# A change to a kernel

A Trainium2 kernel in raw Bass. Each change is traced through the code before it is run; then its result is given, and at the end why.

## The inputs

From the reference program:

~~~python
kernel_name = 'mk_xattn_ffn_d4_seqx_r8_7ae67a'
~~~

The reference program's inputs, by name, type and shape:

~~~text
x: float32 [8, 256, 128]
ctx_1024: float32 [8, 256, 128]
fside_BxSxS2_0: float32 [8, 256, 256]
mask_BxSxS2_bk0: bool [8, 256, 256]
mask_Bx1xSxS2_ik1: int32 [8, 1, 256, 256]
mask_Bx1xSxS2_if1: int32 [8, 1, 256, 256]
L0_xattn_position_bias: float32 [16, 256, 256]
L0_xattn_Wq: float32 [1024, 128]
L0_xattn_Wk: float32 [1024, 128]
L0_xattn_Wv: float32 [1024, 128]
L0_xattn_Wo: float32 [128, 1024]
L0_ffn_keys: float32 [16, 128]
L0_ffn_w1: float32 [16, 512, 128]
L0_ffn_b1: float32 [16, 512]
L0_ffn_w2: float32 [16, 128, 512]
L0_ffn_b2: float32 [16, 128]
L0_ffn_rw: float32 [16, 128]
L0_ffn_rb: float32 [16]
L1_xattn_Wq: float32 [128, 128]
L1_xattn_bq: float32 [128]
L1_xattn_Wk: float32 [128, 128]
L1_xattn_bk: float32 [128]
L1_xattn_Wv: float32 [128, 128]
L1_xattn_bv: float32 [128]
L1_xattn_Wo: float32 [128, 128]
L1_xattn_bo: float32 [128]
L1_ffn_gate_w: float32 [8, 128]
L1_ffn_lb_bias: float32 [8]
L1_ffn_expert_gate_w: float32 [8, 64, 128]
L1_ffn_expert_up_w: float32 [8, 64, 128]
L1_ffn_expert_down_w: float32 [8, 128, 64]
L1_ffn_shared_gate_w: float32 [128, 128]
L1_ffn_shared_up_w: float32 [128, 128]
L1_ffn_shared_down_w: float32 [128, 128]
L2_ffn_gate_w: float32 [16, 128]
L2_ffn_w1: float32 [16, 64, 128]
L2_ffn_w2: float32 [16, 128, 64]
L2_ffn_sfc1: float32 [256, 128]
L2_ffn_sfc2: float32 [256, 128]
L2_ffn_sfc3: float32 [128, 256]
L3_xattn_Wq: float32 [128, 128]
L3_xattn_bq: float32 [128]
L3_xattn_Wk: float32 [128, 128]
L3_xattn_bk: float32 [128]
L3_xattn_Wv: float32 [128, 128]
L3_xattn_bv: float32 [128]
L3_xattn_Wo: float32 [128, 128]
L3_xattn_bo: float32 [128]
L3_ffn_fast_b: float32 [16, 16]
L3_ffn_w_fc: float32 [512, 128]
L3_ffn_w_proj: float32 [128, 512]
L3_ffn_u: float32 [512, 16]
L3_ffn_v: float32 [16, 128]
L3_ffn_gate: float32 []
~~~

## The kernel

This version passes the check below. Parts that the changes do not touch are left out, as marked.

~~~python
from contextlib import ExitStack
import numpy as np
import concourse.bass as bass
from concourse import mybir
F32 = mybir.dt.float32
F16 = mybir.dt.float16
BF16 = mybir.dt.bfloat16
I32 = mybir.dt.int32
U32 = mybir.dt.uint32
U8 = mybir.dt.uint8
ALU = mybir.AluOpType
ACT = mybir.ActivationFunctionType
AX = mybir.AxisListType
P = 128
B = 8
S = 256
SB = S // P
D = 128
TILES = B * SB
CHUNK = 512
CT = CHUNK // P
CHUNKS = B * S // CHUNK
H = 16
HG = 4
GROUPS = H // HG
DH0 = 64
DH = D // H
PAIRS = H // 2
# ... lines 29 to 31 left out
EMAX = 16
# ... lines 33 to 35 left out
LIFT = 10 * float(np.log(2.0))
EPS = 1e-5
ROUND = 1.5 * 2.0 ** 23
def shape_constants():
    pos = np.arange(S, dtype=np.float64)
    base = (np.arange(0, DH, 2) + 0.4 * DH) / (1.4 * DH)
    scale = base[None, :] ** (pos / 512.0)[:, None]
    freq = 1.0 / 10000.0 ** (np.arange(DH // 2) / (DH // 2))
    angle = pos[:, None] * freq[None, :]
    gamma = 1.0 - np.exp(np.linspace(np.log(1 / 32), np.log(1 / 512), H))
    sign = np.tile([-1.0, 1.0], DH // 2)
    turn = []
    for s, g in ((scale, gamma[None, :] ** pos[:, None]), (1 / scale, gamma[None, :] ** -pos[:, None])):
        for f in (np.cos(angle), np.sin(angle)):
            row = np.repeat(f * s, 2, axis=-1)
            if f[0, 0] == 0.0:
                row = row * sign
            turn.append((g[:, :, None] * row[:, None, :]).reshape(S, D))
    turn = np.stack(turn).reshape(4, SB, P, D).transpose(2, 0, 1, 3)
# ... lines 55 to 62 stand in the diff
    drop = np.broadcast_to(drop[:, :, None], (P, HG, P))
    at = np.broadcast_to(np.arange(EMAX, dtype=float), (P, EMAX))
    return {
        "c_eye": np.eye(P), "c_turn": turn, "c_split": split, "c_causal": causal, "c_own": own,
        "c_block": block, "c_expert": expert.astype(float), "c_at": at,
        "c_drop": drop,
    }
class Chain:
    def __init__(self, eng, sem):
        self.eng, self.sem, self.base, self.n = eng, sem, 0, 0
    def step(self, ins):
        ins.then_inc(self.sem, 1)
        self.n += 1
        return self
    def settle(self):
        self.eng.wait_ge(self.sem, self.base + self.n)
    def turn(self, i, per):
        self.start, self.per = self.base + self.n, per
        self.base, self.n = i * per + self.start, 0
    def turned(self, turns):
        assert self.n == self.per, (self.n, self.per)
        self.base, self.n = self.start + turns * self.per, 0
def wait(eng, sem, value):
    if isinstance(value, int) and value <= 0:
        return
    eng.wait_ge(sem, value)
def wait_alone(eng, sem, value, step):
    eng.wait_ge(sem, value)
    eng.sem_inc(step, 1)
class Seq:
    def __init__(self, i, p):
        self.i, self.p, self.b = i, p, i * 2 + p
    def move(self, n):
        return Seq(self.i + (self.p + n) // 2, (self.p + n) % 2) if n else self
def build(nc, io, out, upto=99):
    ctx = ExitStack()
# ... lines 99 to 105 stand in the diff
        def take(shape, dt=F32):
            n = int(np.prod(shape))
            words = -(-n * mybir.dt.size(dt) // 32) * 8
            assert top[0] + words <= width, (top[0], words)
            flat = sbuf[:, top[0]:top[0] + words]
            top[0] += words
            flat = (flat if dt == F32 else flat.bitcast(dt))[:, 0:n]
            if len(shape) == 2:
                flat = flat.rearrange("p (a b) -> p a b", b=shape[1])
            if len(shape) == 3:
                flat = flat.rearrange("p (a b c) -> p a b c", b=shape[1], c=shape[2])
            return flat
        x = take([TILES, D])
        xn_t = take([B * S])
        eye = take([P])
        eye16 = take([P], BF16)
        ones = take([P])
        drop = take([HG, P], BF16)
        split = take([2])
        half = take([TILES])
        phases = top[0]
        drop32 = take([HG, P])
        top[0] = 36800
        far = {}
        for name, shape in (
            ("keys_t", [EMAX]), ("rw_t", [EMAX]), ("rb", [EMAX]), ("b2", [D]), ("at", [EMAX]),
            ("wq1", [HG, P]), ("wk1", [HG, P]), ("wv1", [D]), ("wo1", [D]), ("bq1", [HG]), ("bk1", [HG]),
            ("bv1", [D]), ("bo1", [D]),
            ("gate1", [E1]), ("lb1", [E1]), ("wg1", [5, P]), ("wu1", [5, P]), ("wd1", [5, D]), ("expert", [EMAX // 2, P]),
            ("gate2", [E2]), ("wg2", [10, P]), ("wu2", [2, P]), ("wd2", [10, D]),
# ... lines 136 to 142 stand in the diff
        const_in = sem("const_in")
        far_in = sem("far_in")
        w0_in = sem("w0_in")
        biast_in = [sem(f"biast_in{g}") for g in range(GROUPS)]
        biasq_in = [sem(f"biasq_in{g}") for g in range(GROUPS)]
        eyes_ready = sem("eyes_ready")
        sp_step = sem("sp_step")
        far_loads = [0]
        FAR_LOADS = len(far)
        x_done = sem("x_done")
        x_steps = [0]
        nonlocal_x = [0]
        programs = {"sync": [], "gpsimd": [], "scalar": [], "vector": [], "tensor": []}
        dve_chain = sem("dve_chain")
        chains = {}
        def dve(eng):
            if "v" not in chains:
                chains["v"] = Chain(eng, dve_chain)
            return chains["v"]
        def start_sync(sp):
            sp.dma_start(x, io["x"]).then_inc(x_in, 16)
            sp.dma_start(eye, io["c_eye"]).then_inc(const_in, 16)
            sp.dma_start(split, io["c_split"]).then_inc(const_in, 16)
            sp.dma_start(drop32, io["c_drop"]).then_inc(const_in, 16)
        def start_vector(v):
# ... lines 168 to 171 left out
            v.tensor_copy(eye16, eye).then_inc(eyes_ready, 1)
        programs["sync"].append(start_sync)
        programs["vector"].append(start_vector)
        def far_sync(sp):
            wait(sp, x_done, nonlocal_x[0])
            for name, tile in far.items():
                src = io[name]
                rows = src.shape[0]
                if name in ("rb", "lb1"):
                    src = src.partition_broadcast(P) if len(src.shape) == 1 else src.to_broadcast(list(tile.shape))
                    rows = P
                sp.dma_start(tile[0:rows], src).then_inc(far_in, 16)
# ... lines 184 to 198 left out
        xn = take([TILES, D])
# ... lines 200 to 222 left out
        def norm(kind, need_t=True):
# ... lines 224 to 226 left out
            def vector(v):
                c = dve(v)
                v.wait_ge(x_in, 16)
                wait(v, x_done, at_x)
                if n == 0:
                    v.memset(half, -0.5).then_inc(nrm_dve, 1)
# ... lines 233 to 238 left out
                v.tensor_scalar(var, mv[:, :, 1], EPS, None, ALU.add).then_inc(nrm_dve, 1)
# ... lines 240 to 245 left out
            def pool(g):
                g.wait_ge(nrm_dve, n + 2)
                g.tensor_tensor(rstd, var, half, ALU.pow).then_inc(nrm_rstd, 1)
# ... lines 249 to 258 left out
            def scalar(act):
                for k in range(CHUNKS):
                    act.wait_ge(nrm_turned, CHUNKS * nt + k + 1)
                    act.activation(xn_t[:, k * CHUNK:(k + 1) * CHUNK], bank[k % 2][:, :], ACT.Copy).then_inc(nrm_xt, 1)
# ... lines 263 to 270 left out
        def gate(layer):
            E = (E0, E1, E2)[layer]
# ... lines 273 to 287 left out
            def vector(v):
                c = dve(v)
                if layer == 0:
# ... lines 291 to 294 left out
                    v.wait_ge(g_psum, base["psum"] + 1)
# ... lines 296 to 299 left out
                got = bank[2][:, 0:TILES * E].rearrange("p (t e) -> p t e", e=E)
                v.wait_ge(g_psum, base["psum"] + (1 if layer else 2))
# ... lines 302 to 304 left out
                elif layer == 1:
                    c.step(v.tensor_tensor(L, got, far["lb1"].unsqueeze(1).to_broadcast([P, TILES, E]), ALU.add))
                    c.settle()
                    v.tensor_scalar(hit[:, :, 0:E], L, -1.0, None, ALU.mult).then_inc(g_val, 1)
# ... lines 309 to 334 left out
                G, C, Hh, Hw = gates[:, :, 0:E], chosen[:, :, 0:E], hit[:, :, 0:E], hitw[:, :, 0:E]
                slots = far["at"][:, 0:E].unsqueeze(1).to_broadcast([P, TILES, E])
                for k in range(K):
                    first = k == 0
# ... lines 339 to 345 left out
                if layer == 1:
                    v.tensor_reduce(sums[:, 0:E], G.rearrange("p t e -> p e t"), AX.X, ALU.add)
                    v.tensor_reduce(sums[:, E:2 * E], C.rearrange("p t e -> p e t"), AX.X, ALU.add).then_inc(g_ready, 2)
                    v.wait_ge(g_psum, base["psum"] + 2)
# ... lines 350 to 358 left out
                if layer == 0:
                    for k in range(CHUNKS):
                        v.wait_ge(g_psum, base["psum"] + 3 + k)
                        xs = x[:, CT * k:CT * k + CT, :]
                        v.tensor_tensor(xs, xs, bank[k][:, :].rearrange("p (t d) -> p t d", d=D), ALU.add)\
                         .then_inc(x_done, 1)
            def scalar(act):
# ... lines 366 to 370 left out
                for k in range(CHUNKS):
                    act.wait_ge(g_turned, base["turned"] + k + 1)
                    act.activation(gates_t[0:E, k * CHUNK:(k + 1) * CHUNK], bank[4 + k][0:E, :], ACT.Copy)\
                       .then_inc(g_t, 1)
            def tensor(pe):
# ... lines 376 to 386 left out
                pe.wait_ge(g_ready, base["ready"] + (2 if layer == 1 else 1))
# ... lines 388 to 396 left out
                if layer == 0:
                    for k in range(CHUNKS):
                        pe.wait_ge(g_t, base["turned"] + k + 1)
# ... lines 400 to 408 left out
        SCORES_AHEAD = 7
        MIX_BEHIND = 3
        PROJECT_AT = {12: list(range(12)), 5: [1, 3, 5, 7, 11]}
        OUT_AT = {12: [3, 4, 6, 7, 8], 5: [3, 4]}
        MASKS_AT = [1, 13]
        def plan(first, last, jobs):
            project_at, out_at = PROJECT_AT[jobs], OUT_AT[jobs]
            for n in range(H):
                g, j = divmod(n, HG)
                ahead = divmod(n + SCORES_AHEAD, H)
# ... lines 419 to 462 left out
        def walk(eng, steps, jobs, chain=None):
# ... lines 464 to 478 left out
        def attention(layer, need_t):
            wide = layer == 0
            masked = layer < 3
# ... lines 482 to 504 left out
            x0 = x_steps[0]
# ... lines 506 to 530 left out
            else:
# ... lines 532 to 534 left out
                spread = take([2, S], F16)
# ... lines 536 to 550 left out
            VS = hd + 2
            val = [take([SB, 2, H * VS], F16) for _ in range(2)]
            OT = PAIRS // 2 if wide else 1
            S_BANK, W_BANK, O_BANK, PR, TR = (0, 1), (2, 3), (4, 5), 6, 7
            JOBS = 12 if wide else 5
            QK_JOBS = 8 if wide else 4
# ... lines 557 to 638 left out
            def pool(g):
                if wide:
                    for k in range(GROUPS):
                        g.dma_start(bias_q[:, HG * k:HG * k + HG, :], io["bias0_q"][:, HG * k:HG * k + HG, :])\
                         .then_inc(biasq_in[k], 16)
                else:
                    g.wait_ge(x_done, x0)
                for p in range(2):
                    if not wide:
                        g.memset(qs[p], 0.0)
                    g.memset(val[p], 0.0).then_inc(s["vready"], 1)
                g.wait_ge(s["vready"], 2)
                for p in range(2):
                    g.memset(val[p][:, :, 0, :].rearrange("p t (h c) -> p t h c", c=VS)[:, :, :, hd:hd + 1], 1.0)\
                     .then_inc(s["vready"], 1)
                def split_(g_, q, k, _):
                    g_.wait_ge(s["evacuated"], q.b * JOBS + k + 1)
                    to, _ = part_tiles(q, k)
                    g_.tensor_tensor(to[1], like(x32[:, k % 2, :], to[1]), to[0], ALU.subtract).then_inc(s["halved"], 1)
                def weigh(g_, q, g, j):
                    g_.wait_ge(s["exps"], head(q, g, j) * 2 + 2)
                    g_.tensor_tensor(p_low[:, j, :], exps[:, j, :], p_high[:, j, :], ALU.subtract)\
                      .then_inc(s["probs"], 1)
                steps = {"weigh": weigh}
                if wide:
                    steps["split"] = split_
                walk(g, steps, JOBS)
            def tensor(pe):
# ... lines 667 to 697 left out
                def scores(pe, q, g, j):
                    n = head(q, g, j)
                    wait(pe, s["maxed"], n - 1)
                    if g == 0 and j == 0:
                        if wide:
                            pe.wait_ge(s["evacuated"], q.b * JOBS + QK_JOBS)
                        else:
                            pe.wait_ge(s["halved"], q.b * JOBS + QK_JOBS + AHEAD)
                        if masked:
                            pe.wait_ge(s["masks"], q.b * 2 + 1)
                    sc = bank[S_BANK[j % 2]]
                    if wide:
                        if isinstance(q.b, int) and q.b == 0 and j == 0:
                            pe.wait_ge(biasq_in[g], 16)
                        r, t = 64 * (j % 2), 2 * g + j // 2
                        pe.matmul(sc[:, :], eye16, bias_q[:, HG * g + j, :], start=True, stop=False, skip_group_check=True)
                        pe.matmul(sc[:, :], eye16, add_q[q.p], start=False, stop=False, skip_group_check=True)
                        for m in range(SB):
                            last = pe.matmul(sc[:, m * S:(m + 1) * S], qh[q.p][r:r + DH0, t, m * P:(m + 1) * P],
                                             kh[q.p][r:r + DH0, t, :], start=False, stop=m == 1, skip_group_check=True)
                    else:
                        if masked:
                            pe.matmul(sc[:, :], eye16, add_q[q.p], start=True, stop=False, skip_group_check=True)
                        for m in range(SB):
                            last = pe.matmul(sc[:, m * S:(m + 1) * S], qs[q.p][:, g, j, m * P:(m + 1) * P],
                                             ks[q.p][:, g, :], start=not masked, stop=True,
                                             skip_group_check=masked)
                    last.then_inc(s["scored"], 1)
# ... lines 726 to 761 left out
                def mix(pe, q, g, j):
                    n = head(q, g, j)
                    pe.wait_ge(s["probs"], n + 1)
                    h = HG * g + j
                    if h == 0:
                        pe.wait_ge(s["halved"], q.b * JOBS + JOBS + AHEAD)
                    if wide:
                        if j % 2 == 0:
                            wait(pe, s["gathered"], q.b * PAIRS + h // 2 - 1)
                        o, first, base = bank[O_BANK[(h // 2) % 2]], j % 2 == 0, (j % 2) * SB
                    else:
                        if h == 0:
                            wait(pe, s["gathered"], q.b)
                        o, first, base = bank[O_BANK[q.p]], h == 0, 0
                    vh, vl = (val[q.p][:, :, k, h * VS:(h + 1) * VS] for k in range(2))
                    for m in range(SB):
                        at = (base + m) * VS if wide else (m * H + h) * VS
                        for t in range(SB):
                            keys = slice(t * S + m * P, t * S + (m + 1) * P)
                            for k, (a, b_) in enumerate(((p_high, vh), (p_high, vl), (p_low, vh))):
                                last = pe.matmul(o[:, at:at + VS], a[:, j, keys], b_[:, t, :],
                                                 start=first and m == 0 and t == 0 and k == 0, stop=t == 1 and k == 2,
                                                 skip_group_check=True)
                    last.then_inc(s["mixed"], 1)
# ... lines 786 to 810 left out
            def scalar(act):
# ... lines 812 to 814 left out
                def project(act, q, k, _):
# ... lines 816 to 819 left out
                    if wide or k >= QK_JOBS:
# ... lines 821 to 825 left out
                        scale = DH0 ** -0.5 if wide and k < QK_JOBS // 2 else 1.0
                        to, src = part_tiles(q, k)
# ... lines 828 to 844 left out
                def weigh(act, q, g, j):
# ... lines 846 to 848 left out
                    src = biased[:, j % 2, :] if masked else bank[W_BANK[j % 2]][:, :]
# ... lines 850 to 859 left out
            def vector(v):
# ... lines 861 to 869 left out
                def masks(v, q, k, _):
# ... lines 871 to 878 left out
                    else:
                        v.wait_ge(mask_in[q.p], q.i * 64 + 64)
                        wait(v, s["masks"], q.b * 2 + k)
                        if k == 0:
                            wait(v, s["scored"], q.b * H - H)
# ... lines 884 to 886 left out
                def split_(v, q, k, _):
# ... lines 888 to 893 left out
                    if k == 0:
                        wait(v, s["vready"], 2)
                    kind, pair = divmod(k, 2)
                    c.step(v.tensor_copy(high[:, n, :], x32[:, n, :])).settle()
                    if k == 0:
                        wait(v, s["weighed"], q.b * H - H)
# ... lines 900 to 902 left out
                    if kind == 0:
                        c.step(last).settle()
                        for j in range(HG):
                            rows = slice(j * P // HG, (j + 1) * P // HG)
                            last = v.tensor_copy(qs[q.p][rows, 2 * pair:2 * pair + 2, j, :], spread[rows])
                    last.then_inc(s["halved"], 1)
                def scores(v, q, g, j):
                    v.wait_ge(s["scored"], head(q, g, j) + 1)
                    v.tensor_reduce(row_max[:, g % 2, :, j], bank[S_BANK[j % 2]][:, :].rearrange("p (m c) -> p m c", c=S),
                                    AX.X, ALU.max).then_inc(s["maxed"], 1)
                def cut(v, q, g, _):
                    v.wait_ge(s["maxed"], group(q, g) * HG + HG)
                    if not (isinstance(q.b, int) and q.b == g == 0):
                        v.wait_ge(s["turned"], 1 + (tr_job("maxima", q, g - 1) if g else tr_job("maxima", q.move(-1), GROUPS - 1)))
# ... lines 917 to 921 left out
                def weigh(v, q, g, j):
# ... lines 923 to 926 left out
                    wait(v, s["exps"], n * 2 - 2)
                    if not wide and g == 0 and j == 0:
                        v.wait_ge(s["masks"], q.b * 2 + 2)
                    if wide:
                        if isinstance(q.b, int) and q.b == 0 and j == 0:
                            v.wait_ge(biast_in[g], 16)
                        add = bias_t[:, HG * g + j, :]
                    else:
                        add = add_t[q.p]
                    v.tensor_tensor(biased[:, j % 2, :], bank[W_BANK[j % 2]][:, :], add, ALU.add).then_inc(s["biased"], 1)
                def mix(v, q, g, j):
                    if not wide or j % 2 == 0:
                        return
                    pair = 2 * g + j // 2
                    v.wait_ge(s["mixed"], head(q, g, j) + 1)
                    o = bank[O_BANK[pair % 2]]
                    o = o[:, 0:2 * SB * VS].rearrange("p (j m c) -> p j m c", j=2, c=VS)
                    rd = rden[:, pair % 2]
                    wait(v, s["gathered"], q.b * PAIRS + pair - 1)
                    c.step(v.tensor_scalar(rd, o[:, :, :, hd], 1 / BIG, None, ALU.max)).settle()
                    c.step(v.reciprocal(rd, rd)).settle()
                    to = att[q.p].rearrange("p m (h d) -> p h m d", d=hd)[:, 2 * pair:2 * pair + 2]
                    v.tensor_tensor(to, o[:, :, :, 0:hd], rd.unsqueeze(3).to_broadcast([P, 2, SB, hd]), ALU.mult)\
                     .then_inc(s["gathered"], 1)
                def gather(v, q, _, __):
                    if wide:
                        return
                    v.wait_ge(s["mixed"], q.b * H + H)
                    o = bank[O_BANK[q.p]][:, 0:SB * H * VS].rearrange("p (m h c) -> p m h c", h=H, c=VS)
                    c.step(v.reciprocal(rden, o[:, :, :, hd])).settle()
                    v.tensor_tensor(att[q.p].rearrange("p m (h d) -> p m h d", d=hd), o[:, :, :, 0:hd],
                                    rden.unsqueeze(3).to_broadcast([P, SB, H, hd]), ALU.mult).then_inc(s["gathered"], 1)
                def out(v, q, _, __):
                    v.wait_ge(s["turned"], tr_job("out", q) + 1)
                    xs = x[:, bass.ds(q.b * SB, SB), :]
                    v.tensor_tensor(xs, bank[TR][:, 0:S].rearrange("p (t d) -> p t d", d=D), xs, ALU.add)\
                     .then_inc(x_done, 1)
                    v.wait_ge(x_done, q.b + 1 + x0)
                    v.sem_inc(s["freed"], 1)
                steps = {"masks": masks, "scores": scores, "cut": cut, "weigh": weigh,
# ... lines 967 to 976 left out
        def experts0(gated):
# ... lines 978 to 987 left out
            x0 = x_steps[0]
# ... lines 989 to 994 left out
            SCALE = 2.0 ** 8
# ... lines 996 to 1008 left out
            def sync(sp):
                def load(i, p):
                    e = i * 2 + p
                    sp.dma_start(w1[p], io["w1"][bass.ds(e, 1)].rearrange("e p f -> p (e f)")).then_inc(w_in[p], 16)
                    sp.dma_start(w2[p], io["w2"][bass.ds(e, 1)].rearrange("e p t d -> p (e t d)")).then_inc(w_in[p], 16)
                    sp.dma_start(b1[p], io["b1"][bass.ds(e, 1)].rearrange("e p f -> p (e f)")).then_inc(w_in[p], 16)
                wait(sp, x_done, nonlocal_x[0])
                load(0, 0)
                load(0, 1)
                with sp.Fori(1, E0 // 2) as i:
                    for p in range(2):
                        wait_alone(sp, s["down"], i * TU - TU + (p + 1) * U, sp_step)
                        load(i, p)
            def pool(g):
                g.sem_inc(s["low"], LOW_AHEAD)
                g.wait_ge(nrm_xt, normed)
                for k in range(CHUNKS):
                    c = slice(k * CHUNK, (k + 1) * CHUNK)
                    g.tensor_copy(x16[:, 0, c], xn_t[:, c]).then_inc(s["x16"], 1)
                    g.wait_ge(s["x16"], 2 * k + 1)
                    g.tensor_tensor(x16[:, 1, c], xn_t[:, c], x16[:, 0, c], ALU.subtract).then_inc(s["x16"], 1)
                with g.Fori(0, E0 // 2) as i:
                    for u in range(TU):
                        g.wait_ge(s["hidden"], i * TU + u + 1)
                        g.tensor_tensor(hid16[1][:, u % BUFS, :], hid[:, u % 4, :], hid16[0][:, u % BUFS, :], ALU.subtract)\
                         .then_inc(s["low"], 1)
            def tensor(pe):
                pe.wait_ge(x_done, x0)
# ... lines 1037 to 1050 left out
                def down(i, u):
# ... lines 1052 to 1056 left out
                    for j in range(CT):
                        for k, (h, w) in enumerate(PASSES):
                            last = pe.matmul(bank[4 + out_no % 2][:, j * P:(j + 1) * P],
# ... lines 1060 to 1062 left out
                                             skip_group_check=True)
# ... lines 1064 to 1074 left out
            def scalar(act):
                with act.Fori(0, E0 // 2) as i:
                    for u in range(TU):
# ... lines 1078 to 1081 left out
                        for to in (hid[:, u % 4, :], hid16[0][:, u % BUFS, :]):
                            last = act.activation(to, bank[u % 4][:, :], ACT.Gelu, bias=b1[u // U][:, u % FT0:u % FT0 + 1],
                                                  scale=1 / SCALE)
                        last.then_inc(s["hidden"], 1)
            def vector(v):
# ... lines 1087 to 1094 left out
                def turn(i, last_turn):
                    for n in range(2 * CHUNKS):
                        p, k = divmod(n, CHUNKS)
                        v.wait_ge(s["down"], i * TU + (n + 1) * FT0)
                        v.wait_ge(x_done, i * 2 * CHUNKS + n + x0)
                        for j in range(CT):
                            t = CT * k + j
                            last = v.scalar_tensor_tensor(x[:, t, :], bank[4 + n % 2][:, j * P:(j + 1) * P],
                                                          small_gates[:, t, bass.ds(i * 2 + p, 1)], x[:, t, :],
                                                          ALU.mult, ALU.add)
                        last.then_inc(x_done, 1)
                        v.wait_ge(x_done, i * 2 * CHUNKS + n + 1 + x0)
                        v.sem_inc(s["added"], 1)
                        if k == 0 and not (last_turn and p):
                            split_weights(i + p, 1 - p)
# ... lines 1110 to 1112 left out
                v.wait_ge(x_done, x0)
# ... lines 1114 to 1123 left out
        def feed_forward(layer, waits):
# ... lines 1125 to 1132 left out
            x0 = x_steps[0]
# ... lines 1134 to 1136 left out
            E = (0, E1, E2, 0)[layer]
# ... lines 1138 to 1142 left out
            if layer == 3:
# ... lines 1144 to 1148 left out
                scale = take([8])
# ... lines 1150 to 1154 left out
            else:
                wg, wu, wd = (far[f"w{c}{layer}"] for c in "gud")
                spread = expert1 if layer == 1 else far["expert"]
                SCALE = 2.0 ** 8
# ... lines 1159 to 1164 left out
            def pool(g):
                g.wait_ge(nrm_xt, normed)
                for k in range(CHUNKS):
                    c = slice(k * CHUNK, (k + 1) * CHUNK)
                    g.tensor_copy(x16[:, 0, c], xn_t[:, c]).then_inc(s["x16"], 1)
                    g.wait_ge(s["x16"], 2 * k + 1)
                    g.tensor_tensor(x16[:, 1, c], xn_t[:, c], x16[:, 0, c], ALU.subtract).then_inc(s["x16"], 1)
# ... lines 1172 to 1190 left out
            def tensor(pe):
                pe.sem_inc(s["down"], K)
                pe.wait_ge(x_done, x0)
# ... lines 1194 to 1198 left out
                if layer == 3:
# ... lines 1200 to 1202 left out
                    pe.matmul(bank[1][:, :], far["v"][0:16, :], low[0:16, :], start=True, stop=True).then_inc(made_pe, 1)
# ... lines 1204 to 1209 left out
                with pe.Fori(0, CHUNKS // 2) as i:
# ... lines 1211 to 1230 left out
                    def down(u):
                        p, t = divmod(u, NT)
                        pe.wait_ge(s["hidden"], i * 2 * NT + u + 1 + K)
                        if t == 0:
                            pe.wait_ge(x_done, i * 2 + x0)
                        for j in range(CT):
                            last = pe.matmul(bank[6 + p][:, j * P:(j + 1) * P], hid[:, u % K, j * P:(j + 1) * P],
                                             wd[:, t, :], start=t == 0 and j == 0, stop=t == NT - 1,
                                             skip_group_check=True)
# ... lines 1240 to 1245 left out
            def scalar(act):
                with act.Fori(0, CHUNKS // 2) as i:
                    for u in range(2 * NT):
                        act.wait_ge(s["inner"], i * 2 * NT + u + 1)
                        act.wait_ge(s["hidden"], i * 2 * NT + u + 1)
                        act.activation(acted[:, u % K, :], bank[u % 2][:, :], ACT.Relu if layer == 3 else ACT.Silu,
                                       scale=1.0 if layer == 3 else 1 / SCALE)\
                           .then_inc(s["acted"], 1)
            def vector(v):
                c = dve(v)
                v.sem_inc(s["hidden"], K)
                if layer == 3:
                    v.wait_ge(made_pe, 1)
                    v.tensor_copy(low[0:16, :], bank[0][0:16, :]).then_inc(made, 1)
                    for n, (w, to, shape) in enumerate(((far["w_fc"], fc_e, 4), (far["w_proj"], proj_e, 1))):
# ... lines 1261 to 1275 left out
                        v.tensor_tensor(to3, t3, sc.unsqueeze(2).to_broadcast(wide), ALU.mult).then_inc(made, 1)
# ... lines 1277 to 1285 left out
                with v.Fori(0, CHUNKS // 2) as i:
                    c.turn(i, 2 * (routed if layer == 1 else 0))
                    for u in range(2 * NT):
# ... lines 1289 to 1294 left out
                        elif up_of(t) and gated(t):
                            c.step(v.scalar_tensor_tensor(h, bank[2 + u % 2][:, :], 1 / SCALE, a, ALU.mult, ALU.mult)).settle()
                            last = v.tensor_tensor(h, h, bank[4 + u % 2][:, :], ALU.mult)
                        elif gated(t):
                            last = v.tensor_tensor(h, a, bank[4 + u % 2][:, :], ALU.mult)
                        else:
                            last = v.scalar_tensor_tensor(h, bank[2 + u % 2][:, :], 1 / SCALE, a, ALU.mult, ALU.mult)
                        last.then_inc(s["hidden"], 1)
                        if t == 0 and p == 1:
                            add(v, i, 0)
                    add(v, i, 1)
                    c.turned(CHUNKS // 2)
            def add(v, i, p):
                v.wait_ge(s["down"], i * 2 * NT + (p + 1) * NT + K)
                xs = x[:, bass.ds((i * 2 + p) * CT, CT), :]
                v.tensor_tensor(xs, bank[6 + p][:, :].rearrange("p (t d) -> p t d", d=D), xs, ALU.add).then_inc(x_done, 1)
            def sync(sp):
                with sp.Fori(0, CHUNKS) as i:
                    wait_alone(sp, x_done, i + 1 + x0, sp_step)
                    sp.dma_start(out[:, bass.ds(i * CT, CT), :], x[:, bass.ds(i * CT, CT), :]).then_inc(stored, 16)
                sp.wait_ge(stored, 16 * CHUNKS)
            programs["tensor"].append(tensor)
            programs["scalar"].append(scalar)
            programs["vector"].append(vector)
            if layer < 3:
                programs["gpsimd"].append(pool)
            if layer == 3:
                programs["sync"].append(sync)
        def retention():
            s = {k: sem("r_" + k) for k in (
                "rotated",
                "turned",
                "spread",
                "scored",
                "masked",
                "mixed",
# ... lines 1331 to 1488 stand in the diff
        def sublayers():
            norm(0)
            attention(0, turns[0])
            yield
            nonlocal_x[0] = x_steps[0]
            programs["sync"].append(far_sync)
            norm(1)
            experts0(gate(0))
            yield
            norm(2)
            attention(1, turns[0])
            yield
            norm(3)
            feed_forward(1, [(g_t, gate(1)), (g_const, 2)])
            yield
            norm(4, need_t=False)
            retention()
            yield
            norm(5)
            feed_forward(2, [(g_t, gate(2))])
            yield
            norm(6)
            attention(3, turns[0])
            yield
            norm(7)
            feed_forward(3, [(nrm_xt, CHUNKS * turns[0])])
            yield
        for n, _ in enumerate(sublayers()):
            if n + 1 == upto:
                break
        block = ctx.enter_context(nc.Block())
        @block.sync
# ... lines 1521 to 1539 left out
def laid_out(a):
# ... lines 1541 to 1565 left out
    rows = (HG * np.arange(GROUPS)[:, None, None] + np.arange(HG)[None, :, None]) * DH + np.arange(32)[None, None] % DH
    rows = rows.reshape(GROUPS, P)
# ... lines 1568 to 1597 left out
def kernel(**inputs):
# ... lines 1599 to 1602 left out
    io = {n: nc.dram_tensor(n, a.shape, mybir.dt.from_np(a.dtype), kind="ExternalInput").ap()
# ... lines 1604 to 1608 left out
~~~

## The check

Each version is built for the chip and then run in the instruction-level simulator with its race detector on. The run must end, and the outputs must be finite and agree with the reference within bounds. A version can fail by a data race, a semaphore race, a deadlock, NaN or inf, wrong values, a read of memory that it has not written, or a refusal by the build. The simulator fills memory that was never written with NaN and refuses most reads of bytes that still belong to an earlier tile.

## Change 1, to the kernel above

~~~diff
--- before.py
+++ after.py
@@ -55,8 +55,8 @@
     p = np.arange(P)
     row = p % 32
     split = np.stack([-(row // 8 >= 2).astype(float), -(row // 8 % 2 == 1).astype(float)], 1)
-    causal = (p[None, :] >= p[:, None]).astype(float)
-    own = (p[:, None] // DH == np.arange(H)[None, :]).astype(float)
+    causal = (np.arange(P // 2)[None, :] >= p[:, None] % (P // 2)).astype(float)
+    own = (p[:, None] // DH % HG == np.arange(HG)[None, :]).astype(float)
     block = (p[:, None] // DH == p[None, :] // DH).astype(float)
     expert = (np.arange(EMAX)[:, None, None] == 2 * np.arange(EMAX // 2)[None, :, None] + p[None, None, :] // 64)
     drop = -(p[:, None] // 2 == np.arange(HG)[None, :] * (P // HG // 2)).astype(float)
@@ -99,7 +99,8 @@
     with ctx:
         def sem(name):
             return ctx.enter_context(nc.semaphore(name))
-        bank = [ctx.enter_context(nc.psum_tensor(f"bank{k}", [P, 512], F32)) for k in range(8)]
+        psum = ctx.enter_context(nc.psum_tensor("bank", [P, 8 * 512], F32))
+        bank = [psum[:, k * 512:(k + 1) * 512] for k in range(8)]
         width = 53100
         sbuf = ctx.enter_context(nc.sbuf_tensor("sbuf", [P, width], F32))
         top = [0]
@@ -136,7 +137,7 @@
             ("wq3", [HG, P]), ("wk3", [HG, P]), ("wv3", [D]), ("wo3", [D]), ("bq3", [HG]), ("bk3", [HG]),
             ("bv3", [D]), ("bo3", [D]),
             ("w_fc", [4, D]), ("w_proj", [F0]), ("u_t", [F0]), ("v", [D]), ("fast_b", [16]), ("gate", [1]),
-            ("causal", [P]), ("own", [H]), ("block", [P]), ("turn", [4 * SB * D]),
+            ("causal", [P // 2]), ("own", [HG]), ("block", [P]), ("turn", [4 * SB * D]),
         ):
             far[name] = take(shape)
         x_in = sem("x_in")
@@ -1331,158 +1332,149 @@
                 "state",
                 "kept",
                 "output",
-                "ready",
             )}
-            c_in = [sem(f"r_c_in{p}") for p in range(2)]
+            LOADS = 4
+            c_in = [sem(f"r_c_in{k}") for k in range(LOADS)]
             x0 = x_steps[0]
-            x_steps[0] += B
+            x_steps[0] += 2 * B
             normed = CHUNKS * norms[0]
             top[0] = body
-            tok = [take([SB, D]) for _ in range(2)]
+            C = P // 2
+            tok = take([TILES, D])
             qk = [take([2, SB, D]) for _ in range(2)]
             turn_a = take([2, SB, D])
             turn_b = take([2, SB, D])
             k_t = [take([S]) for _ in range(2)]
             q_t = [take([S]) for _ in range(2)]
-            q_own = [take([H, S]) for _ in range(2)]
-            v_own = [take([SB, H * D + 8 * H]) for _ in range(2)]
-            prob = take([3, HG, P])
-            kept = take([P])
+            q_own = [take([HG, S]) for _ in range(2)]
+            prob = [take([H, C]) for _ in range(4)]
+            kept = [take([3, P]) for _ in range(2)]
             assert top[0] <= 36800
             turn = far["turn"].rearrange("p (k t d) -> p k t d", k=4, d=D)
-            UNITS = SB * GROUPS
-            def plan_r(first, last):
-                for u in range(UNITS):
-                    yield "scores", 0, u
-                    if u >= 1:
-                        yield "mix", 0, u - 1
-                    if u == 1 and not last:
-                        yield "rotate", 1, 0
-                    if u == 2:
-                        yield "state", 0, 0
-                    if u == 4 and not last:
-                        yield "turn", 1, 0
-                    if u == 1 and not first:
-                        yield "add", -1, 0
-                yield "mix", 0, UNITS - 1
-                yield "inter", 0, 0
-            def walk_r(eng, steps, chain=None):
-                def go(order, at):
-                    for name, ahead, u in order:
-                        if name in steps:
-                            steps[name](eng, at.move(ahead), u)
-                go([("rotate", 0, 0), ("turn", 0, 0)], Seq(0, 0))
-                go(plan_r(True, False), Seq(0, 0))
-                with eng.Fori(0, B // 2 - 1) as i:
-                    if chain:
-                        chain.turn(i, steps["chained"])
-                    go(plan_r(False, False), Seq(i, 1))
-                    go(plan_r(False, False), Seq(i + 1, 0))
-                    if chain:
-                        chain.turned(B // 2 - 1)
-                go(plan_r(False, True), Seq(B // 2 - 1, 1))
-                go([("add", 0, 0)], Seq(B // 2 - 1, 1))
+            def out_at(b, half):
+                return bank[6 + half][C * half:C * half + C, (b % 2) * S:(b % 2) * S + S]
             def sync(sp):
                 wait(sp, x_done, x0)
-                def load(i, p):
-                    sp.dma_start(tok[p], io["ctx"][:, bass.ds((i * 2 + p) * SB, SB), :]).then_inc(c_in[p], 16)
-                load(0, 0)
-                load(0, 1)
-                with sp.Fori(1, B // 2) as i:
-                    for p in range(2):
-                        wait_alone(sp, s["state"], i * 2 + p - 1, sp_step)
-                        wait_alone(sp, s["spread"], i * 2 + p - 1, sp_step)
-                        load(i, p)
-            def pool(g):
-                g.wait_ge(x_done, x0)
-                for p in range(2):
-                    g.memset(v_own[p], 0.0).then_inc(s["ready"], 1)
+                per = TILES // LOADS
+                for k in range(LOADS):
+                    sp.dma_start(tok[:, k * per:k * per + per], io["ctx"][:, k * per:k * per + per, :])\
+                      .then_inc(c_in[k], 16)
             def tensor(pe):
-                def turn_pe(pe, q, _):
-                    pe.wait_ge(s["rotated"], q.b + 1)
-                    wait(pe, s["spread"], q.b)
+                def turn_pe(b):
+                    pe.wait_ge(s["rotated"], b + 1)
+                    wait(pe, s["spread"], b)
                     for k in range(2):
                         for t in range(SB):
-                            last = pe.transpose(bank[2][:, k * S + t * P:k * S + (t + 1) * P], qk[q.p][:, k, t, :], eye)
+                            last = pe.transpose(bank[4][:, k * S + t * P:k * S + (t + 1) * P], qk[b % 2][:, k, t, :], eye)
                     last.then_inc(s["turned"], 1)
-                def scores(pe, q, u):
-                    t, g = divmod(u, GROUPS)
-                    if u == 0:
-                        pe.wait_ge(s["spread"], q.b + 1)
-                    wait(pe, s["masked"], q.b * UNITS + u - 1)
-                    pe.matmul(bank[u % 2][:, :], k_t[q.p][:, t * P:(t + 1) * P],
-                              q_own[q.p][:, HG * g:HG * g + HG, t * P:(t + 1) * P], start=True, stop=True)\
-                      .then_inc(s["scored"], 1)
-                def mix(pe, q, u):
-                    t, g = divmod(u, GROUPS)
-                    pe.wait_ge(s["masked"], q.b * UNITS + u + 1)
-                    if u == 0:
-                        wait(pe, x_done, q.b - 1 + x0)
-                    for j in range(HG):
-                        h = HG * g + j
-                        last = pe.matmul(bank[4 + q.p][:, t * P:(t + 1) * P], prob[:, u % 3, j, :],
-                                         v_own[q.p][:, t, h * D:(h + 1) * D], start=u == 0 and j == 0,
-                                         stop=g == GROUPS - 1 and j == HG - 1 and t == 0, skip_group_check=True)
+                def scores(b, t):
+                    pe.wait_ge(s["spread"], b + 1)
+                    wait(pe, s["masked"], 2 * (b - 1) + t + 1)
+                    for half in range(2):
+                        for g in range(GROUPS):
+                            at = t * P + half * C
+                            last = pe.matmul(bank[g][C * half:C * half + C, t * S:t * S + S],
+                                             k_t[b % 2][32 * g:32 * g + 32, at:at + C],
+                                             q_own[b % 2][32 * g:32 * g + 32, :, at:at + C], start=True, stop=True)
+                    last.then_inc(s["scored"], 1)
+                def state(b):
+                    wait(pe, s["kept"], b)
+                    key = qk[b % 2]
+                    pe.matmul(bank[5][:, 0:P], key[0:C, 1, 0, :], tok[0:C, SB * b, :], start=True, stop=True,
+                              skip_group_check=True)
+                    pe.matmul(bank[5][:, P:2 * P], key[:, 1, 0, :], tok[:, SB * b, :], start=False, stop=True,
+                              skip_group_check=True)
+                    pe.matmul(bank[5][:, 2 * P:3 * P], key[:, 1, 0, :], tok[:, SB * b, :], start=False, stop=False,
+                              skip_group_check=True)
+                    pe.matmul(bank[5][:, 2 * P:3 * P], key[0:C, 1, 1, :], tok[0:C, SB * b + 1, :], start=False, stop=True,
+                              skip_group_check=True).then_inc(s["state"], 1)
+                def mix(b, t):
+                    pe.wait_ge(s["masked"], 2 * b + t + 1)
+                    if t == 0:
+                        wait(pe, x_done, x0 + 2 * (b - 1) if b > 1 else 0)
+                    p = prob[(2 * b + t) % 4]
+                    for h in range(H):
+                        for half in range(2):
+                            rows = slice(C * half, C * half + C)
+                            last = pe.matmul(out_at(b, half)[:, t * D + h * DH:t * D + (h + 1) * DH], p[rows, h, :],
+                                             tok[rows, SB * b + t, h * DH:(h + 1) * DH], start=t == 0 and h == 0,
+                                             stop=t == 0 and half == 0 and h == H - 1, skip_group_check=True)
                     last.then_inc(s["mixed"], 1)
-                def state(pe, q, _):
-                    pe.wait_ge(s["rotated"], q.b + 1)
-                    wait(pe, s["kept"], q.b)
-                    pe.matmul(bank[3][:, 0:P], qk[q.p][:, 1, 0, :], tok[q.p][:, 0, :], start=True, stop=True)\
-                      .then_inc(s["state"], 1)
-                def inter(pe, q, _):
-                    pe.wait_ge(s["kept"], q.b + 1)
-                    pe.matmul(bank[4 + q.p][:, P:2 * P], q_t[q.p][:, P:2 * P], kept, start=False, stop=True,
-                              skip_group_check=True).then_inc(s["output"], 1)
-                walk_r(pe, {"turn": turn_pe, "scores": scores, "mix": mix, "state": state, "inter": inter})
+                def inter(b):
+                    pe.wait_ge(s["kept"], b + 1)
+                    for k in range(3):
+                        t, half = divmod(k + 1, 2)
+                        last = pe.matmul(out_at(b, half)[:, t * D:(t + 1) * D],
+                                         q_t[b % 2][:, (k + 1) * C:(k + 2) * C], kept[b % 2][:, k, :], start=False,
+                                         stop=True, skip_group_check=True)
+                    last.then_inc(s["output"], 1)
+                turn_pe(0)
+                for b in range(B):
+                    for t in range(SB):
+                        scores(b, t)
+                    state(b)
+                    if b + 1 < B:
+                        turn_pe(b + 1)
+                    for t in range(SB):
+                        mix(b, t)
+                    inter(b)
             def scalar(act):
                 act.wait_ge(far_in, 16 * FAR_LOADS)
-                act.wait_ge(s["ready"], 2)
-                def turn_act(act, q, _):
-                    act.wait_ge(s["turned"], q.b + 1)
-                    wait(act, s["output"], q.b - 1)
-                    act.activation(k_t[q.p], bank[2][:, S:2 * S], ACT.Copy)
-                    act.activation(q_t[q.p], bank[2][:, 0:S], ACT.Copy)
-                    for t in range(SB):
-                        act.activation(v_own[q.p][:, t, 0:H * (D + DH)].rearrange("p (h c) -> p h c", c=D + DH)[:, :, 0:DH],
-                                       tok[q.p][:, t, :].rearrange("p (h d) -> p h d", d=DH), ACT.Copy)
-                    for h in range(H):
-                        last = act.activation(q_own[q.p][:, h, :], bank[2][:, 0:S], ACT.Copy, scale=far["own"][:, h:h + 1])
-                    last.then_inc(s["spread"], 1)
-                walk_r(act, {"turn": turn_act})
+                for b in range(B):
+                    act.wait_ge(s["turned"], b + 1)
+                    wait(act, s["output"], b - 1)
+                    act.activation(k_t[b % 2], bank[4][:, S:2 * S], ACT.Copy)
+                    for j in range(HG):
+                        act.activation(q_own[b % 2][:, j, :], bank[4][:, 0:S], ACT.Copy, scale=far["own"][:, j:j + 1])
+                    act.activation(q_t[b % 2], bank[4][:, 0:S], ACT.Copy).then_inc(s["spread"], 1)
             def vector(v):
                 c = dve(v)
                 v.wait_ge(far_in, 16 * FAR_LOADS)
                 v.wait_ge(nrm_xn, normed)
-                def rotate(v, q, _):
-                    v.wait_ge(c_in[q.p], q.i * 16 + 16)
-                    wait(v, s["state"], q.b - 1)
+                def rotate(b):
+                    v.wait_ge(c_in[b * SB * LOADS // TILES], 16)
+                    wait(v, s["state"], b - 1)
                     for k in range(2):
-                        src = tok[q.p] if k else xn[:, bass.ds(q.b * SB, SB), :]
+                        src = (tok if k else xn)[:, b * SB:(b + 1) * SB, :]
                         pair = src.rearrange("p t (n two) -> p t n two", two=2)
                         ta, tb = turn_a[:, k], turn_b[:, k].rearrange("p t (n two) -> p t n two", two=2)
                         sn = turn[:, 2 * k + 1].rearrange("p t (n two) -> p t n two", two=2)
                         v.tensor_tensor(ta, src, turn[:, 2 * k], ALU.mult)
                         v.tensor_tensor(tb[:, :, :, 0], pair[:, :, :, 1], sn[:, :, :, 0], ALU.mult)
                         c.step(v.tensor_tensor(tb[:, :, :, 1], pair[:, :, :, 0], sn[:, :, :, 1], ALU.mult)).settle()
-                        last = v.tensor_tensor(qk[q.p][:, k], ta, turn_b[:, k], ALU.add)
+                        last = v.tensor_tensor(qk[b % 2][:, k], ta, turn_b[:, k], ALU.add)
                     last.then_inc(s["rotated"], 1)
-                def scores(v, q, u):
-                    v.wait_ge(s["scored"], q.b * UNITS + u + 1)
-                    wait(v, s["mixed"], q.b * UNITS + u - 2)
-                    v.tensor_tensor(prob[:, u % 3], bank[u % 2][:, :].rearrange("p (h c) -> p h c", c=P),
-                                    far["causal"].unsqueeze(1).to_broadcast([P, HG, P]), ALU.mult).then_inc(s["masked"], 1)
-                def state(v, q, _):
-                    v.wait_ge(s["state"], q.b + 1)
-                    wait(v, s["output"], q.b)
-                    v.tensor_tensor(kept, bank[3][:, 0:P], far["block"], ALU.mult).then_inc(s["kept"], 1)
-                def add(v, q, _):
-                    v.wait_ge(s["output"], q.b + 1)
-                    xs = x[:, bass.ds(q.b * SB, SB), :]
-                    v.tensor_tensor(xs, bank[4 + q.p][:, 0:S].rearrange("p (t d) -> p t d", d=D), xs, ALU.add)\
-                     .then_inc(x_done, 1)
-                walk_r(v, {"rotate": rotate, "scores": scores, "state": state, "add": add, "chained": 4}, c)
+                def mask(b, t):
+                    v.wait_ge(s["scored"], 2 * b + t + 1)
+                    wait(v, s["mixed"], 2 * (b - 2) + t + 1)
+                    got = psum[:, 0:GROUPS * 512].rearrange("p (g c) -> p g c", c=512)[:, :, t * S:t * S + S]
+                    v.tensor_tensor(prob[(2 * b + t) % 4].rearrange("p (g j) c -> p g j c", j=HG),
+                                    got.rearrange("p g (j c) -> p g j c", c=C),
+                                    far["causal"].unsqueeze(1).unsqueeze(1).to_broadcast([P, GROUPS, HG, C]),
+                                    ALU.mult).then_inc(s["masked"], 1)
+                def state(b):
+                    v.wait_ge(s["state"], b + 1)
+                    wait(v, s["output"], b - 1)
+                    v.tensor_tensor(kept[b % 2], bank[5][:, 0:3 * P].rearrange("p (k d) -> p k d", d=P),
+                                    far["block"].unsqueeze(1).to_broadcast([P, 3, P]), ALU.mult).then_inc(s["kept"], 1)
+                def add(b):
+                    v.wait_ge(s["output"], b + 1)
+                    for half in range(2):
+                        xs = x[C * half:C * half + C, b * SB:(b + 1) * SB, :]
+                        v.tensor_tensor(xs, out_at(b, half).rearrange("p (t d) -> p t d", d=D), xs, ALU.add)\
+                         .then_inc(x_done, 1)
+                rotate(0)
+                rotate(1)
+                for b in range(B):
+                    for t in range(SB):
+                        mask(b, t)
+                    state(b)
+                    if b + 2 < B:
+                        rotate(b + 2)
+                    if b:
+                        add(b - 1)
+                add(B - 1)
             programs["sync"].append(sync)
-            programs["gpsimd"].append(pool)
             programs["tensor"].append(tensor)
             programs["scalar"].append(scalar)
             programs["vector"].append(vector)
~~~

### Trace

1. The hunks, in order.
 - Constants: `causal` becomes [P, 64], repeating every 64 partitions; `own` becomes [P, HG].
 - PSUM: eight bank tensors become one `psum` tensor [P, 4096], and `bank[k]` becomes a slice of 512 fp32.
 - `far`: the shapes of `causal` and `own` shrink to match.
 - `retention`: semaphore `ready` goes and `c_in` grows from 2 to 4. `x_steps` rises by 2*B. `tok` holds all tiles. `q_own`, `prob` and `kept` are resized, and `v_own` and the pool program go. Scores use banks 0-3, transposes bank 4, states bank 5 and outputs banks 6 and 7. Loops over b are unrolled.

2. Space. New words: tok 2048, qk 1024, turn_a and turn_b 1024, k_t 512, q_t 512, q_own 2048, prob 4096, kept 768, in all 12032. The old total was about 22144 from the same `body`, so `assert top[0] <= 36800` holds.

3. Loads. `per` is 4 tiles and batch b uses tiles 2b and 2b+1. `c_in[b * SB * LOADS // TILES]` is `c_in[b // 2]`: 0 for b=0, 1 for b=3, 3 for b=7. Each semaphore gets 16 once. PE reads `tok` directly, but only after `pe.wait_ge(s["rotated"], b + 1)`, which follows the vector's wait. Nothing rewrites `tok`, so the removed reload waits are not needed.

4. Arithmetic of scores. Rows 32g..32g+31 hold heads 4g..4g+3, and `own` picks `p // 8 % 4 == j`, so `q_own[:, j]` isolates one head within each group. The output is 64 keys by 4*64 = 256 queries at columns `t * S`. The mask tests query c >= key p % 64, inside one 64-token chunk. `prob` viewed as `(g j) c` gives head 4g+j. The values are right.

5. Arithmetic of state. Column block 0 is chunk 0, block 1 is chunks 0-1, and block 2 is chunks 0-1 plus the first half of tile 1. `start=True` on the first matmul clears bank 5's bits in all four quadrants. Blocks 1 and 2 then overwrite, and the last matmul accumulates. `inter` takes k=0,1,2 to (t, half) = (0,1), (1,0), (1,1), with query columns `(k + 1) * C`. That matches.

6. Output accumulation. Can `start=t == 0 and h == 0` erase a sum? For each half it clears the bits of one bank in the two written quadrants. Later heads and t=1 use other columns, so they overwrite, and `inter` then adds. Batch b-1 shares the bank at other columns, but its `inter` precedes on PE and only bits are cleared. No sum is lost.

7. Row tiles. The four groups sit at rows 0, 32, 64, 96 and each writes its own bank g. The two halves in `mix` write banks 6 and 7. In `state` the 64-row and 128-row matmuls into bank 5 overlap in rows. No pair of disjoint row tiles shares a bank. Start partitions 0/32/64/96 for rows and 0/64 for outputs are legal.

8. Mask operand legality. `got` has free dims [512,4], [64,4], [1,64], three at most, as in the passing `mix` multiply. It spans four banks with one PSUM input; the Trainium skill's advanced details say that trn2 may read several banks in one instruction.

9. Buffer reuse.
 - `prob[(2b+t)%4]`: waits `mixed` >= 2(b-2)+t+1; for b=2, t=0 that is 1, so mix(0,0) is done.
 - `k_t`, `q_t`, `q_own`: ACT waits `output` >= b-1, so batch b-2 is finished.
 - `qk`: rotate(b+2) waits `state` >= b+1.
 - `kept`: waits `output` >= b-1.
 - `turn_a` and `turn_b` in rotate(0) followed by rotate(1): the settle inside k=1 covers the k=0 add, and the next settle covers the k=1 add.
 All close at byte level.

10. Deadlock. PE runs scores, state, turn(b+1), mix, inter. Vector runs mask, mask, state, rotate(b+2), add(b-1). turn(1) needs `rotated` 2, given before the loop. mix(7,0) needs `x_done` x0+12, that is add(5), done in vector trip 6. state(7) needs `kept` 7 from trip 6. No cycle. `x_done` gets two per batch, 16 in all, matching `2 * B`.

11. Bank sharing in scores. Does anything keep PE off banks 0-3 while a mask reads them? PE: `wait(pe, s["masked"], 2 * (b - 1) + t + 1)`. For b=0 the values are -1 and 0, so both waits are skipped. scores(0,0) writes columns 0..255 of banks 0-3 and raises `scored` to 1. PE goes straight on to scores(0,1), columns 256..511 of the same banks, both partition halves. mask(0,0) starts at `scored` 1 and reads columns 0..255 of those banks on all 128 partitions. Nothing orders the two.
 For b=3 the waits are 5 and 6. mask(3,0) would make `masked` 7, so scores(3,1) is again free while mask(3,0) reads. The last batch, with 13 and 14, is the same.

12. Are disjoint columns enough? The Trainium skill's PSUM page says no: a TensorE write and a VectorE read in one bank and quadrant at the same time collide even at disjoint columns, and the guard has to be by bank × quadrant. Here banks 0-3 and all four quadrants are shared. The bytes are disjoint, so a purely byte-based check would let it through; a bank-level check would not.

13. The same in the outputs. `out_at` alternates column halves of one bank: batch b and b-1 both use bank 6, partitions 0-63, and bank 7, partitions 64-127. mix(b,0) waits `x0 + 2 * (b - 1)`, which is only add(b-2). For b=1 the wait is skipped, so mix(1,0) writes bank 6 at columns 256.. while add(0) may read bank 6 at columns 0..255. In trip 1 add(0) comes after mask(1,1), which also releases mix(1,1), so the overlap is likely. The removed code put alternate batches in `bank[4 + q.p]` and alternate units in `bank[u % 2]`, whole banks each time.

14. Banks 4 and 5. turn(b+1) waits `spread` b+1, so ACT has left bank 4. state(b) waits `kept` b, so bank 5 is free. These close.

15. Weighing. Arithmetic, space, byte-level reuse and progress all close. The open fault is bank sharing between TensorE writes and VectorE reads: first at scores(0,1) against mask(0,0), unordered on every schedule and nearly sure to overlap, then mix(b,0) against add(b-1). The forecast is a PSUM bank conflict; the remaining doubt is whether the check judges by bank or by bytes.

Verdict before the run: it fails with a data race (chance of passing: 37 in 100).

### Result

The version failed with a data race.

~~~text
PsumBankConflict: PSUM bank conflict (core 0): DVE READ(bank) and the earlier PE WRITE(bank) both use PSUM bank 0, partitions 0-31, and nothing orders them: the earlier instruction is PE instruction #10296 and engine DVE is only synchronized with PE instructions through #10295.
Prior Instruction I-15034 :  PE Matmult wait:S[r_spread]>=1 out=[dt.float32@bank_set+256:[[4096, 64], [1, 256]]] in=[dt.float32@sbuf_set+16608:[[53100, 32], [256, 4], [1, 64]], dt.float32@sbuf_set+15584:[[53100, 32], [1, 64]]] start_tensor_calc=True stop_tensor_calc=True tile_size=(32, 64) tile_position=(0, 0) 
Current Instruction I-7746 : DVE TensorTensor wait:S[r_scored]>=1 out=[dt.float32@sbuf_set+18528:[[53100, 128], [1, 1024]]] in=[dt.float32@bank_set:[[4096, 128], [512, 4], [1, 256]], dt.float32@sbuf_set+47576:[[53100, 128], [0, 4], [0, 4], [1, 64]]] op=AluOpType.mult  update:S[r_masked]++1
~~~

## Trying a fix

Step 11 already found it: I-15034 is group 0's scores(0,1) matmul at bank column 256, and I-7746 is mask(0,0) behind r_scored>=1. DVE knows PE only through #10295, while #10296 writes bank 0, partitions 0-31. Step 13 names the same slip in out_at.

~~~diff
--- before.py
+++ after.py
@@ -1353,5 +1353,5 @@
             turn = far["turn"].rearrange("p (k t d) -> p k t d", k=4, d=D)
             def out_at(b, half):
-                return bank[6 + half][C * half:C * half + C, (b % 2) * S:(b % 2) * S + S]
+                return bank[6 + (b + half) % 2][C * half:C * half + C, (b % 2) * S:(b % 2) * S + S]
             def sync(sp):
                 wait(sp, x_done, x0)
@@ -1370,5 +1370,5 @@
                 def scores(b, t):
                     pe.wait_ge(s["spread"], b + 1)
-                    wait(pe, s["masked"], 2 * (b - 1) + t + 1)
+                    wait(pe, s["masked"], 2 * b + t)
                     for half in range(2):
                         for g in range(GROUPS):
~~~

Every scores call now follows all earlier masks. mask(b,0) needs only scores(b,0), so no cycle arises. Adjacent batches' outputs take opposite bank and quadrant pairs, while the two halves of one batch stay in separate banks; the wait on add(b-2) still guards reuse. The risks are a conflict rule coarser than quadrants for banks 6 and 7, or a numerical fault that the conflict hid. Space and counts are unchanged. Chance of passing: 85 in 100.

The patched version passed the check.

The run confirms that the two edits together pass; neither was tested alone, and the patched version was not run on a chip. The patch cures both sharings without excess order. It gives up the overlap of `scores(b, 1)` with `mask(b, 0)`, while adjacent batches' outputs may still overlap. "mask(b,0) needs only scores(b,0)" is false: from b=2 it also waits for `mixed` 2(b-2)+1, which causes no cycle.

## Why change 1 failed

The Trainium skill's PSUM page decides the case: a TensorE write and a VectorE read must not meet in one bank and quadrant, even at disjoint columns.

The kernel before change 1 used `bank[u % 2]` and waited for `masked` up to unit u-2, so writer and reader held different banks. A chip would be harmed if the accesses overlap: the page measures `PSUM_COLLISION` and wrong reads. This kernel on a chip: not run.

The trace in hindsight. The forecast was right. Step 11 decided it, with the exact pair of the message, and step 12 gave the rule. Steps 2 and 11 hold in their numbers: 12032 words, and the waits -1, 0, 5, 6, 13 and 14.

The result settles the doubt in step 15: the check does not judge by bytes alone. Its message names bank 0 with partitions 0-31, and the two accesses use different columns.

Step 13's second fault is real in the code: `mix(1, 0)` has no wait on `add(0)`, yet shares banks 6 and 7 in the same quadrants. That it overlaps in time is a guess, and the failing run stopped before showing it. The patched version lacks it: with `bank[6 + (b + half) % 2]`, batches b and b-1 share no bank and quadrant pair, and the existing wait on `add(b - 2)` covers the next use of each pair.

To carry over. When a change packs two alternating stages into column halves of the same PSUM banks, check that any two accesses from different engines to one bank and quadrant, reads and writes alike, are ordered, even where their columns differ. Here each TensorE write has to wait for every earlier VectorE read of that bank and quadrant, not only for the last reader of its own columns.
